# A change to a kernel

A Trainium2 kernel in raw Bass for eight cores. Each change is traced through the code before it is run; then its result is given, and at the end why.

## The inputs

From the reference program:

~~~python
kernel_name = 'mk_seq_preln_d1_jaxref_2048_523892'
def setup_inputs(seed: int = 0):
    np.random.seed(seed)
    _w = jnp.asarray
    def _L0_attn_setup():
        import jax, jax.numpy as jnp
        import numpy as np
        DIM = 2048
        N_HEAD = 16
        HEAD_DIM = DIM // N_HEAD
        key = jax.random.key(seed)
        k1, k2, k3 = jax.random.split(key, 3)
        B, N = (8, 4096)
        x = jax.random.normal(k1, (B, N, DIM), dtype=jnp.float32)
        w_qkv = jax.random.normal(k2, (3 * DIM, DIM), dtype=jnp.float32) * DIM ** (-0.5)
        w_proj = jax.random.normal(k3, (DIM, DIM), dtype=jnp.float32) * DIM ** (-0.5)
        return {'x': x, 'w_qkv': w_qkv, 'w_proj': w_proj}
    _L0_attn_in = _L0_attn_setup()
    def _L0_ffn_setup():
        import jax, jax.numpy as jnp
        import numpy as np
        LHS_BITS = 8
        RHS_BITS = 8
        def fake_quant(x, bits, axes):
            qmax = 2.0 ** (bits - 1) - 1.0
            amax = jnp.max(jnp.abs(x), axis=axes, keepdims=True)
            scale = jnp.where(amax > 0, amax / qmax, jnp.ones_like(amax))
            q = jnp.clip(jnp.round(x / scale), -qmax, qmax) * scale
            return x + jax.lax.stop_gradient(q - x)
        key = jax.random.key(seed)
        k1, k2, k3 = jax.random.split(key, 3)
        B, S, D, F = (4, 2048, 2048, 2048)
        x = jax.random.normal(k1, (B, S, D), dtype=jnp.float32)
        kernel = jax.random.normal(k2, (D, F), dtype=jnp.float32) * (1.0 / np.sqrt(D))
        bias = jax.random.normal(k3, (F,), dtype=jnp.float32) * 0.02
        return {'x': x, 'kernel': kernel, 'bias': bias}
    _L0_ffn_in = _L0_ffn_setup()
    _d = {
        "L0_attn_x": _L0_attn_in["x"],
        "L0_attn_w_qkv": _L0_attn_in["w_qkv"],
        "L0_attn_w_proj": _L0_attn_in["w_proj"],
        "L0_ffn_kernel": _L0_ffn_in["kernel"],
        "L0_ffn_bias": _L0_ffn_in["bias"],
    }
    _x0 = _d["L0_attn_x"]
    _d["L0_attn_x"] = jax.random.normal(jax.random.fold_in(jax.random.key(seed), 1), (1, 8192, 2048), dtype=_x0.dtype)
    del _x0
    return _d
~~~

## The kernel

This version passes the check below.

~~~python
import numpy as np
import ml_dtypes
import concourse.bass as bass
import concourse.mybir as mybir
from concourse.bass_utils import run_bass_kernel_spmd
BF = ml_dtypes.bfloat16
F32 = mybir.dt.float32
BF16 = mybir.dt.bfloat16
AF = mybir.ActivationFunctionType
ALU = mybir.AluOpType
AX = mybir.AxisListType
NL, D, H, HD, E = 1024, 2048, 16, 128, 6144
NT, NC, NE, NG = 8, 16, 48, 32
SCALE = float(HD) ** -0.5
EPS = 1e-5
GUARD = 1e-30
Q = 1.0 / 127.0
MAGIC = 12582912.0
NW = 6
HEADE = 4
TAILE = NW
PREP0, PREPN = 10, 4
JOBS = ([(e, 0) for e in range(HEADE)] + [(e, 1) for e in range(HEADE)]
        + [(e, h) for e in range(HEADE, NE - TAILE) for h in range(2)]
        + [(e, 0) for e in range(NE - TAILE, NE)]
        + [(e, 1) for e in range(NE - TAILE, NE)])
NJ = len(JOBS)
JIDX = {jb: j for j, jb in enumerate(JOBS)}
NQ = NJ - TAILE
P0 = TAILE
Y0 = P0 + 32
NS = Y0 + 32
L0, LP = P0 + 5, 6
SLOTB = (0, 1, 5)
def _qbank(j):
    if j >= NQ:
        return SLOTB[(j - NQ) % 3]
    return j % 5 if j < NQ - 10 else j % 3
QBANK = [_qbank(j) for j in range(NJ)]
QPREV = [max([i for i in range(j) if QBANK[i] == QBANK[j]], default=None)
         for j in range(NJ)]
def build_program():
    nc = bass.Bass("TRN2", target_bir_lowering=False)
    d_xatt = nc.dram_tensor("x_att", [NL, D], F32, kind="ExternalInput").ap()
    d_xres = nc.dram_tensor("x_res", [NL, D], F32, kind="ExternalInput").ap()
    d_wqkv = nc.dram_tensor("wqkv", [128 * NE, D], F32, kind="ExternalInput").ap()
    d_wp = nc.dram_tensor("wp", [512, 8192], F32, kind="ExternalInput").ap()
    d_wk = nc.dram_tensor("wk", [D, D], F32, kind="ExternalInput").ap()
    d_bias = nc.dram_tensor("bias", [1, D], F32, kind="ExternalInput").ap()
    d_ident = nc.dram_tensor("ident", [128, 128], BF16, kind="ExternalInput").ap()
    d_neg = nc.dram_tensor("neg", [128, 128], BF16, kind="ExternalInput").ap()
    d_out = nc.dram_tensor("out", [NL, D], F32, kind="ExternalOutput").ap()
    d_kq = nc.dram_tensor("kq_spill", [512, 8192], BF16).ap()
    d_bq = nc.dram_tensor("bq_spill", [1, D], F32).ap()
    BASE = 16640
    def A(name, shape, dt, offset):
        return nc.alloc_sbuf_tensor_at(name, shape, dt, offset=BASE + offset)
    aT = A("aT", [128, 16384], BF16, offset=0)
    qT = A("qT", [128, 16384], BF16, offset=32768)
    kT = A("kT", [128, 16384], BF16, offset=65536)
    vT = A("vT", [128, 16384], BF16, offset=98304)
    wpq = [A(f"wpq{u}", [128, 8192], BF16,
             offset=131072 + 16384 * u) for u in range(4)]
    wqb = [A(f"wqb{i}", [128, 2048], BF16, offset=180224 + 4096 * i)
           for i in range(NW)]
    Ebuf = [A(f"Ebuf{i}", [128, 512], BF16, offset=204800 + 1024 * i)
            for i in range(2)]
    aTT = [A(f"aTT{i}", [128, 512], BF16, offset=206848 + 1024 * i)
           for i in range(2)]
    ident = A("ident", [128, 128], BF16, offset=210944)
    neg = A("neg", [128, 128], BF16, offset=211200)
    cols = A("cols", [128, 312], F32, offset=211456)
    xbuf = [A(f"xbuf{t}", [128, 2048], F32,
              offset=(131072 + 8192 * t) if t < 6 else (65536 + 8192 * (t - 6)))
            for t in range(NT)]
    abuf = [A(f"abuf{i}", [128, 2048], BF16, offset=81920 + 4096 * i)
            for i in range(4)]
    wkf = [A(f"wkf{i}", [128, 2048], F32, offset=163840 + 8192 * i)
           for i in range(2)]
    kqr = [A(f"kqr{i}", [128, 2048], BF16, offset=155648 + 4096 * i)
           for i in range(2)]
    kM = A("kM", [128, 128], F32, offset=204800)
    kMT = A("kMT", [128, 128], F32, offset=205312)
    kE = A("kE", [128, 256], F32, offset=205824)
    kRow = A("kRow", [128, 256], F32, offset=206848)
    kSm = A("kSm", [128, 32], F32, offset=207872)
    sT = qT
    xqT = A("xqT", [128, 16384], BF16, offset=32768)
    xr = A("xr", [128, 16384], F32, offset=65536)
    kq = [A(f"kq{u}", [128, 8192], BF16,
            offset=16384 if u == 0 else 131072 + 16384 * (u - 1))
          for u in range(4)]
    V8 = [A(f"V8{i}", [128, 2048], BF16, offset=4096 * i) for i in range(2)]
    zb = A("zb", [128, 2048], F32, offset=8192)
    qx = A("qx", [128, 2048], BF16, offset=196608)
    bqb = A("bqb", [128, 2048], F32, offset=0)
    tt = [A(f"tt{i}", [128, 2048], F32, offset=180224 + 8192 * i)
          for i in range(2)]
    def cc(i, n=1):
        return cols[:, i:i + n]
    C_BN = [0, 24]
    C_BN2 = [48, 72]
    C_MV = [96 + 2 * t for t in range(8)]
    C_RS = [112 + t for t in range(8)]
    C_NB = [120 + t for t in range(8)]
    C_KA, C_KS, C_KR = 128, 129, 130
    C_NM = [164, 168]
    C_DEN = [180, 184]
    C_RD = [188, 192]
    C_MV2 = [196 + 2 * t for t in range(8)]
    C_NMU = [212 + t for t in range(8)]
    C_RS2 = [220 + t for t in range(8)]
    C_AM = [228 + t for t in range(8)]
    C_SC = [287 + t for t in range(8)]
    C_RR = [244 + t for t in range(8)]
    C_SX = [252 + t for t in range(8)]
    C_YM = [260, 262]
    C_SY = [268 + t for t in range(8)]
    C_RY = [276 + t for t in range(8)]
    C_EPS = 284
    C_NMG = 286
    pF = [nc.alloc_psum_tensor(f"pF{i}", [128, 512], F32) for i in range(6)]
    pH = [nc.alloc_psum_tensor(f"pH{i}", [128, 1024], BF16) for i in range(2)]
    sems, cnt = {}, {}
    def S_(name):
        if name not in sems:
            sems[name] = nc.semaphore(name).__enter__()
            cnt[name] = 0
        return sems[name]
    def inc(instr, name, k=1):
        h = S_(name)
        instr.then_inc(h, k)
        cnt[name] += k
        return (name, cnt[name])
    def wt(eng, handle):
        eng.wait_ge(S_(handle[0]), handle[1])
    def xr_half(b, h):
        c0 = 8192 * h + 1024 * b
        return xr[:, c0:c0 + 1024]
    def xr_quarter(b, u):
        c0 = 8192 * (u // 2) + 1024 * b + 512 * (u % 2)
        return xr[:, c0:c0 + 512]
    def xr_tile(b):
        return xr.rearrange("p (h b c) -> p b h c", h=2, b=8)[:, b, :, :]
    def halves(tile):
        return tile.rearrange("p (h c) -> p h c", h=2)
    def qkv_dst(e, h):
        T = (qT, kT, vT)[e // 16]
        return T.rearrange("p (x i t) -> p i x t", x=128, i=16, t=8)[
            :, e % 16, 64 * h:64 * h + 64, :]
    def qkv_src(j):
        return pF[QBANK[j]][:, :].rearrange("p (x t) -> p x t", x=64, t=8)
    def at_dst(t, hb):
        n0 = 128 * (t % 4)
        return aT.rearrange("p (h c n) -> p h c n", h=2, c=NC)[
            :, t // 4, 8 * hb:8 * hb + 8, n0:n0 + 128]
    def wait_job_evac(eng, j):
        if j % 2 == 0:
            eng.wait_ge(S_("qEvV"), j // 2 + 1)
        else:
            eng.wait_ge(S_("qEvS"), j // 2 + 1)
    with nc.Block() as blk:
        @blk.sync
        def _(sync):
            for t in range(NT):
                inc(sync.dma_start(xbuf[t][:, :],
                                   d_xatt[128 * t:128 * (t + 1), :]),
                    f"xL{t}", 16)
            sync.wait_ge(S_("qMM"), 3)
            inc(sync.dma_start(wkf[1][:, :], d_bias.partition_broadcast(128)),
                "bL", 16)
            inc(sync.dma_start(wkf[0][:, :], d_wk[0:128, :]), "kL0", 16)
            sync.wait_ge(S_("bQ"), 1)
            inc(sync.dma_start(d_bq[:, :], wkf[1][0:1, :]), "bSt", 16)
            sync.wait_ge(S_("bSt"), 16)
            inc(sync.dma_start(wkf[1][:, :], d_wk[128:256, :]), "kL1", 16)
            for ft in range(NC):
                sync.wait_ge(S_("kQ"), ft + 1)
                if ft + 2 < NC:
                    inc(sync.dma_start(
                        wkf[ft % 2][:, :],
                        d_wk[128 * (ft + 2):128 * (ft + 3), :]),
                        f"kL{ft % 2}", 16)
                u, f4 = ft // 4, ft % 4
                inc(sync.dma_start(
                    d_kq[128 * u:128 * (u + 1), 2048 * f4:2048 * (f4 + 1)],
                    kqr[ft % 2][:, :]), f"kSp{ft % 2}", 16)
            def v_transpose(b):
                if b == 0:
                    sync.wait_ge(S_("qEvV"), NQ // 2)
                    sync.wait_ge(S_("qEvS"), NQ // 2)
                elif b == 4:
                    sync.wait_ge(S_("qEvV"), NJ // 2)
                    sync.wait_ge(S_("qEvS"), NJ // 2)
                if b >= 2:
                    sync.wait_ge(S_("tO"), 4 * b - 4)
                inc(sync.dma_start_transpose(
                    V8[b % 2].rearrange("p (c n) -> p c n", c=NC),
                    vT[:, 2048 * b:2048 * (b + 1)]), f"vT{b}", 16)
            def l_transpose(b):
                sync.wait_ge(S_("lQ"), 2 * b + 2)
                inc(sync.dma_start_transpose(
                    xqT[:, 2048 * b:2048 * (b + 1)].rearrange(
                        "p (c n) -> p c n", c=NC), qx[:, :]), f"lT{b}", 16)
            def kq_load(u):
                if u == 0:
                    sync.wait_ge(S_("kSp0"), 128)
                    sync.wait_ge(S_("kSp1"), 128)
                    sync.wait_ge(S_("qMM"), NJ)
                else:
                    sync.wait_ge(S_("pMM"), 28 + u)
                inc(sync.dma_start(kq[u][:, :], d_kq[128 * u:128 * (u + 1), :]),
                    f"kqL{u}", 16)
            def out_store(k):
                sync.wait_ge(S_("yR"), k + 1)
                inc(sync.dma_start(
                    d_out[128 * k:128 * (k + 1), :].rearrange(
                        "p (h c) -> p h c", h=2), xr_tile(k)), "oS", 16)
            for b in range(5):
                v_transpose(b)
            kq_load(0)
            l_transpose(0)
            v_transpose(5)
            v_transpose(6)
            l_transpose(1)
            v_transpose(7)
            l_transpose(2)
            sync.wait_ge(S_("tO"), NG)
            inc(sync.dma_start(bqb[:, :], d_bq.partition_broadcast(128)),
                "bqL", 16)
            kq_load(1)
            l_transpose(3)
            kq_load(2)
            kq_load(3)
            l_transpose(4)
            out_store(0)
            l_transpose(5)
            out_store(1)
            l_transpose(6)
            out_store(2)
            out_store(3)
            l_transpose(7)
            for k in range(4, NT - 1):
                out_store(k)
            k = NT - 1
            for i, u in enumerate((3, 0, 2, 1)):
                sync.wait_ge(S_("yRq"), i + 1)
                inc(sync.dma_start(
                    d_out[128 * k:128 * (k + 1), 512 * u:512 * (u + 1)],
                    xr_quarter(k, u)), "oS", 16)
            sync.wait_ge(S_("oS"), 16 * (NT + 3))
        @blk.gpsimd
        def _(g):
            def wq_load(e):
                inc(g.dma_start(wqb[e % NW][:, :],
                                d_wqkv[128 * e:128 * (e + 1), :]),
                    f"wL{e % NW}", 16)
            def wp_load(u, i):
                inc(g.dma_start(wpq[u][:, 2048 * i:2048 * (i + 1)],
                                d_wp[128 * u:128 * (u + 1),
                                     2048 * i:2048 * (i + 1)]),
                    f"wpL{u}", 16)
            for e in range(NE):
                if e < 3:
                    g.wait_ge(S_(f"xL{2 * e + 2}"), 16)
                elif e == 3:
                    g.wait_ge(S_("xL7"), 16)
                if e >= NW:
                    g.wait_ge(S_("qMM"), JIDX[(e - NW, 1)] + 1)
                wq_load(e)
                if 36 <= e < 48:
                    u, i = (e - 36) // 4, (e - 36) % 4
                    if u == 1 and i == 2:
                        g.wait_ge(S_("kSp0"), 128)
                        g.wait_ge(S_("kSp1"), 128)
                    wp_load(u, i)
            for i in range(4):
                g.wait_ge(S_("qMM"), JIDX[(NE - TAILE + i, 1)] + 1)
                wp_load(3, i)
            tu = tt[(NT - 1) % 2][:, 1024:1536]
            g.wait_ge(S_("yS"), NT)
            h = inc(g.tensor_scalar(tu, tu, cc(C_RY[NT - 1]), MAGIC, ALU.mult,
                                    ALU.add), "gS")
            wt(g, h)
            inc(g.tensor_scalar(tu, tu, MAGIC, MAGIC, ALU.max, ALU.subtract),
                "yG")
        @blk.scalar
        def _(s):
            def norm(t):
                s.wait_ge(S_("aVar"), t + 1)
                h = inc(s.activation(cc(C_RS[t]), cc(C_MV[t] + 1), AF.Ln,
                                     bias=cc(C_EPS)), "sS")
                wt(s, h)
                h = inc(s.activation(cc(C_RS[t]), cc(C_RS[t]), AF.Exp,
                                     scale=-0.5), "sS")
                wt(s, h)
                s.wait_ge(S_("aMu"), t + 1)
                h = inc(s.mul(cc(C_NB[t]), cc(C_NB[t]), cc(C_RS[t])), "sS")
                wt(s, h)
                if t >= 4:
                    s.wait_ge(S_("aT"), 2 * (t - 3))
                inc(s.activation(abuf[t % 4][:, :], xbuf[t][:, :], AF.Identity,
                                 bias=cc(C_NB[t]), scale=cc(C_RS[t])), "aN")
            def at_evac(t):
                s.wait_ge(S_("aT"), 2 * t + 2)
                src = pH[1][:, :].rearrange("p (c n) -> p c n", c=8)
                inc(s.copy(at_dst(t, 1), src), "aEvS")
            def q_evac(j):
                e, h = JOBS[j]
                s.wait_ge(S_("qMM"), j + 1)
                if e < 16:
                    inc(s.activation(qkv_dst(e, h), qkv_src(j), AF.Copy,
                                     scale=SCALE), "qEvS")
                else:
                    inc(s.copy(qkv_dst(e, h), qkv_src(j)), "qEvS")
            def k_round(ft):
                s.wait_ge(S_("kSc"), ft + 1)
                inc(s.activation(wkf[ft % 2][:, :], wkf[ft % 2][:, :], AF.Copy,
                                 bias=MAGIC), "kZ")
            def exps(g):
                s.wait_ge(S_("vMx"), g + 1)
                if g >= 2:
                    s.wait_ge(S_("tA"), g - 1)
                for j in range(4):
                    cs = slice(128 * j, 128 * (j + 1))
                    i = s.activation(Ebuf[g % 2][:, cs], pF[3 + g % 2][:, cs],
                                     AF.Exp, bias=cc(C_NM[g % 2] + j),
                                     accum_out=cc(C_DEN[g % 2] + j))
                inc(i, "sEx")
            def xres_load(b):
                s.wait_ge(S_("tS"), 4 * b + 4)
                s.wait_ge(S_(f"vT{b}"), 16)
                inc(s.dma_start(
                    xr_tile(b), d_xres[128 * b:128 * (b + 1), :].rearrange(
                        "p (h c) -> p h c", h=2)), f"xrL{b}", 16)
            def att_evac(g):
                s.wait_ge(S_("tA"), g + 1)
                if g >= 2:
                    s.wait_ge(S_("tO"), g - 1)
                inc(s.copy(aTT[g % 2][:, :], pH[g % 2][:, 0:512]), "sAT")
            def st_evac(g):
                s.wait_ge(S_("tO"), g + 1)
                inc(s.copy(sT[:, 512 * g:512 * (g + 1)], pF[2][:, :]), "sSt")
            def l_center(b, h):
                cs = slice(1024 * h, 1024 * (h + 1))
                if h == 0:
                    s.wait_ge(S_("lMu"), b + 1)
                    if b >= 1:
                        s.wait_ge(S_("lQ"), 2 * b)
                inc(s.activation(zb[:, cs], xr_half(b, h), AF.Identity,
                                 bias=cc(C_NMU[b])), "lC")
            def l_rstd(b):
                h = inc(s.activation(cc(C_RS2[b]), cc(C_MV2[b] + 1), AF.Ln,
                                     bias=cc(C_EPS)), "sS")
                wt(s, h)
                inc(s.activation(cc(C_RS2[b]), cc(C_RS2[b]), AF.Exp,
                                 scale=-0.5), "lRs")
            def l_round(b, h):
                cs = slice(1024 * h, 1024 * (h + 1))
                if h == 0:
                    s.wait_ge(S_("lR"), b + 1)
                inc(s.activation(zb[:, cs], zb[:, cs], AF.Copy,
                                 bias=MAGIC, scale=cc(C_RR[b])), "lZ")
            def y_round(k):
                s.wait_ge(S_("yS"), k + 1)
                h = inc(s.activation(tt[k % 2][:, :], tt[k % 2][:, :], AF.Copy,
                                     bias=MAGIC, scale=cc(C_RY[k])), "sS")
                wt(s, h)
                inc(s.activation(tt[k % 2][:, :], tt[k % 2][:, :], AF.Relu,
                                 bias=cc(C_NMG)), "yZ")
            s.wait_ge(S_("vNmg"), 1)
            inc(s.dma_start(ident[:, :], d_ident[:, :]), "cL", 16)
            inc(s.dma_start(neg[:, :], d_neg[:, :]), "cL", 16)
            s.wait_ge(S_("aVar0"), 1)
            inc(s.activation(cc(C_EPS + 1), cc(C_EPS), AF.Ln), "sS")
            for t in range(4):
                norm(t)
                if t >= 1:
                    at_evac(t - 1)
            at_evac(3)
            for t in range(4, NT):
                norm(t)
                if t >= 5:
                    at_evac(t - 1)
            at_evac(NT - 1)
            for j in range(NQ):
                if j % 2 == 1:
                    q_evac(j)
                ft, ph = (j - PREP0) // PREPN, (j - PREP0) % PREPN
                if ph == 2 and 0 <= ft < NC:
                    k_round(ft)
            for sl in range(NS + 2):
                if sl >= 3 and sl - 3 < NG:
                    st_evac(sl - 3)
                if 1 <= sl <= TAILE and (NQ + sl - 1) % 2 == 1:
                    q_evac(NQ + sl - 1)
                if sl < NG:
                    exps(sl)
                if sl < NG and sl % 4 == 3:
                    xres_load(sl // 4)
                if 1 <= sl and sl - 1 < NG:
                    att_evac(sl - 1)
                b, r = (sl - L0) // LP, (sl - L0) % LP
                if 0 <= b < NT:
                    if r < 2:
                        l_center(b, r)
                    if r == 0:
                        l_rstd(b)
                    if 3 <= r < 5:
                        l_round(b, r - 3)
                r = sl - Y0 - 5
                if r >= 0 and r % 4 == 0 and r // 4 < NT - 1:
                    y_round(r // 4)
            k = NT - 1
            s.wait_ge(S_("yS"), NT)
            for u in range(2):
                cs = slice(512 * u, 512 * (u + 1))
                h = inc(s.activation(tt[k % 2][:, cs], tt[k % 2][:, cs], AF.Copy,
                                     bias=MAGIC, scale=cc(C_RY[k])), "sS")
                wt(s, h)
                inc(s.activation(tt[k % 2][:, cs], tt[k % 2][:, cs], AF.Relu,
                                 bias=cc(C_NMG)), "yQ")
        @blk.vector
        def _(v):
            def stats(t):
                v.wait_ge(S_(f"xL{t}"), 16)
                c0 = C_BN[t % 2]
                for q4 in range(4):
                    h = inc(v.bn_stats(cc(c0 + 6 * q4, 6),
                                       xbuf[t][:, 512 * q4:512 * (q4 + 1)]),
                            "vS")
                wt(v, h)
                h = inc(v.bn_aggr(cc(C_MV[t], 2), cc(c0, 24)), "aVar")
                wt(v, h)
                inc(v.tensor_scalar(cc(C_NB[t]), cc(C_MV[t]), -1.0, None,
                                    ALU.mult), "aMu")
            def at_evac(t):
                v.wait_ge(S_("aT"), 2 * t + 1)
                src = pH[0][:, :].rearrange("p (c n) -> p c n", c=8)
                inc(v.tensor_copy(at_dst(t, 0), src), "aEvV")
            def q_evac(j):
                e, h = JOBS[j]
                v.wait_ge(S_("qMM"), j + 1)
                if e < 16:
                    inc(v.tensor_scalar(qkv_dst(e, h), qkv_src(j), SCALE, None,
                                        ALU.mult), "qEvV")
                else:
                    inc(v.tensor_copy(qkv_dst(e, h), qkv_src(j)), "qEvV")
            def scale_of(amax, sc, rc, name):
                h = inc(v.tensor_scalar(sc, amax, Q, GUARD, ALU.mult, ALU.max),
                        "vS")
                wt(v, h)
                return inc(v.reciprocal(rc, sc), name)
            def bias_quant():
                v.wait_ge(S_("bL"), 16)
                h = inc(v.reduce_max(cc(C_KA), wkf[1][:, :], AX.X,
                                     apply_absolute_value=True), "vS")
                wt(v, h)
                h = scale_of(cc(C_KA), cc(C_KS), cc(C_KR), "vS")
                wt(v, h)
                h = inc(v.tensor_scalar(wkf[1][:, :], wkf[1][:, :],
                                        cc(C_KR), MAGIC, ALU.mult, ALU.add),
                        "vS")
                wt(v, h)
                inc(v.tensor_scalar(wkf[1][:, :], wkf[1][:, :], MAGIC,
                                    cc(C_KS), ALU.subtract, ALU.mult), "bQ")
            def k_scale(ft):
                v.wait_ge(S_(f"kL{ft % 2}"), 16 * (ft // 2 + 1))
                w3 = wkf[ft % 2].rearrange("p (c n) -> p n c", c=NC)
                h = inc(v.reduce_max(kM[:, :], w3, AX.X,
                                     apply_absolute_value=True), "vS")
                wt(v, h)
                h = inc(v.transpose(kMT[:, :], kM[:, :]), "vS")
                wt(v, h)
                h = inc(v.tensor_reduce(
                    kSm[:, 0:4], kMT.rearrange("p (j n) -> p j n", j=4), AX.X,
                    ALU.max), "vS")
                wt(v, h)
                for q in range(1, 4):
                    h = inc(v.tensor_copy(kSm[0:32, 4 * q:4 * q + 4],
                                          kSm[32 * q:32 * q + 32, 0:4]), "vS")
                wt(v, h)
                h = inc(v.tensor_reduce(
                    kSm[0:32, 16:20],
                    kSm[0:32, 0:16].rearrange("p (q j) -> p j q", q=4), AX.X,
                    ALU.max), "vS")
                wt(v, h)
                h = inc(v.tensor_scalar(kSm[0:32, 20:24], kSm[0:32, 16:20], Q,
                                        GUARD, ALU.mult, ALU.max), "vS")
                wt(v, h)
                h = inc(v.reciprocal(kSm[0:32, 24:28], kSm[0:32, 20:24]), "vS")
                wt(v, h)
                for q in range(1, 4):
                    h = inc(v.tensor_copy(kSm[32 * q:32 * q + 32, 20:28],
                                          kSm[0:32, 20:28]), "vS")
                wt(v, h)
                h = inc(v.tensor_copy(
                    kE.rearrange("p (j n) -> p j n", j=8),
                    kSm[:, 20:28].unsqueeze(2).broadcast_to([128, 8, 32])),
                    "vS")
                wt(v, h)
                return inc(v.transpose(kRow[:, :], kE[:, :]), "vS")
            def row_of(i):
                return kRow[:, 128 * i:128 * (i + 1)].unsqueeze(1).broadcast_to(
                    [128, NC, 128])
            def k_mult(ft, h):
                wt(v, h)
                w3 = wkf[ft % 2].rearrange("p (c n) -> p c n", c=NC)
                inc(v.tensor_tensor(w3, w3, row_of(1), ALU.mult), "kSc")
            def k_quant(ft):
                v.wait_ge(S_("kZ"), ft + 1)
                if ft >= 2:
                    v.wait_ge(S_(f"kSp{ft % 2}"), 16 * (ft // 2))
                inc(v.scalar_tensor_tensor(
                    kqr[ft % 2].rearrange("p (c n) -> p c n", c=NC),
                    wkf[ft % 2].rearrange("p (c n) -> p c n", c=NC), MAGIC,
                    row_of(0), ALU.subtract, ALU.mult), "kQ")
            def row_max(g):
                v.wait_ge(S_("tS"), g + 1)
                inc(v.tensor_reduce(
                    cc(C_NM[g % 2], 4),
                    pF[3 + g % 2].rearrange("p (j n) -> p j n", j=4), AX.X,
                    ALU.max, negate=True), "vMx")
            def a_norm(g):
                v.wait_ge(S_("sEx"), g + 1)
                h = inc(v.reciprocal(cc(C_RD[g % 2], 4), cc(C_DEN[g % 2], 4)),
                        "vS")
                wt(v, h)
                e3 = Ebuf[g % 2].rearrange("p (j n) -> p j n", j=4)
                rb = cc(C_RD[g % 2], 4).unsqueeze(2).broadcast_to([128, 4, 128])
                inc(v.tensor_tensor(e3, e3, rb, ALU.mult), "vNm")
            def p_evac(b, u):
                v.wait_ge(S_("pMM"), 4 * b + u + 1)
                if u == 0:
                    v.wait_ge(S_(f"xrL{b}"), 16)
                xq4 = xr_quarter(b, u)
                h = inc(v.tensor_tensor(xq4, pF[SLOTB[(P0 + 4 * b + u) % 3]][:, :], xq4,
                                        ALU.add), "pEv")
                wt(v, h)
                return inc(v.bn_stats(cc(C_BN2[b % 2] + 6 * u, 6), xq4), "vS")
            def l_mean(b, h):
                wt(v, h)
                h = inc(v.bn_aggr(cc(C_MV2[b], 2), cc(C_BN2[b % 2], 24)), "vS")
                wt(v, h)
                inc(v.tensor_scalar(cc(C_NMU[b]), cc(C_MV2[b]), -1.0, None,
                                    ALU.mult), "lMu")
            def l_max(b, h):
                cs = slice(1024 * h, 1024 * (h + 1))
                v.wait_ge(S_("lC"), 2 * b + h + 1)
                return inc(v.reduce_max(cc(C_AM[b] + 8 * h), zb[:, cs], AX.X,
                                        apply_absolute_value=True), "vS")
            def l_scale(b, h0, h1):
                wt(v, h0)
                wt(v, h1)
                h = inc(v.tensor_tensor(cc(C_AM[b]), cc(C_AM[b]),
                                        cc(C_AM[b] + 8), ALU.max), "vS")
                wt(v, h)
                scale_of(cc(C_AM[b]), cc(C_SC[b]), cc(C_RR[b]), "lR")
                v.wait_ge(S_("lRs"), b + 1)
                inc(v.tensor_tensor(cc(C_SX[b]), cc(C_SC[b]), cc(C_RS2[b]),
                                    ALU.mult), "lSx")
            def l_quant(b, h):
                cs = slice(1024 * h, 1024 * (h + 1))
                v.wait_ge(S_("lZ"), 2 * b + h + 1)
                if b >= 1 and h == 0:
                    v.wait_ge(S_(f"lT{b - 1}"), 16)
                inc(v.tensor_scalar(qx[:, cs], zb[:, cs], MAGIC, None,
                                    ALU.subtract), "lQ")
            def y_evac(k, u):
                v.wait_ge(S_("yMM"), 4 * k + u + 1)
                if u == 0:
                    v.wait_ge(S_("lSx"), k + 1)
                if k == 0 and u == 0:
                    v.wait_ge(S_("bqL"), 16)
                cs = slice(512 * u, 512 * (u + 1))
                return inc(v.scalar_tensor_tensor(
                    tt[k % 2][:, cs], pF[(4 * k + u) % 4][:, :], cc(C_SX[k]),
                    bqb[:, cs], ALU.mult, ALU.add), "yEv")
            def y_scale(k, h):
                wt(v, h)
                h = inc(v.reduce_max(cc(C_YM[k % 2]), tt[k % 2][:, :], AX.X),
                        "vS")
                wt(v, h)
                scale_of(cc(C_YM[k % 2]), cc(C_SY[k]), cc(C_RY[k]), "yS")
            def y_add(k):
                v.wait_ge(S_("yZ"), k + 1)
                inc(v.scalar_tensor_tensor(xr_tile(k), halves(tt[k % 2]),
                                           cc(C_SY[k]), xr_tile(k), ALU.mult,
                                           ALU.add), "yR")
            inc(v.memset(cc(C_EPS), EPS), "aVar0")
            inc(v.memset(cc(C_NMG), -MAGIC), "vNmg")
            stats(0)
            for t in range(1, 4):
                stats(t)
                at_evac(t - 1)
            at_evac(3)
            stats(4)
            for t in range(5, NT):
                stats(t)
                at_evac(t - 1)
            at_evac(NT - 1)
            for j in range(NQ):
                if j % 2 == 0:
                    q_evac(j)
                if j == PREP0 - 4:
                    bias_quant()
                ft, ph = (j - PREP0) // PREPN, (j - PREP0) % PREPN
                if ph == 0 and 0 <= ft < NC:
                    h_ks = k_scale(ft)
                if ph == 1 and 0 <= ft < NC:
                    k_mult(ft, h_ks)
                if ph == 3 and 0 <= ft < NC:
                    k_quant(ft)
            for sl in range(NS + 1):
                if sl < NG:
                    row_max(sl)
                f = sl - 1
                if 0 <= f < TAILE and (NQ + f) % 2 == 0:
                    q_evac(NQ + f)
                if P0 <= f < Y0:
                    b, u = (f - P0) // 4, (f - P0) % 4
                    h_bn = p_evac(b, u)
                    if u == 3:
                        l_mean(b, h_bn)
                if Y0 <= f < NS - 1:
                    k, u = (f - Y0) // 4, (f - Y0) % 4
                    h_ev = y_evac(k, u)
                    if u == 3 and k < NT - 1:
                        y_scale(k, h_ev)
                    if k == NT - 1 and u >= 1:
                        if u == 1:
                            wt(v, h_ev)
                            h_y0 = inc(v.reduce_max(
                                cc(C_YM[k % 2] + 1), tt[k % 2][:, 0:1024], AX.X),
                                "vS")
                        if u == 2:
                            wt(v, h_ev)
                            h_y1 = inc(v.reduce_max(
                                cc(C_YM[k % 2] + 2), tt[k % 2][:, 1024:1536],
                                AX.X), "vS")
                if sl < NG:
                    a_norm(sl)
                b, r = (sl - L0) // LP, (sl - L0) % LP
                if 0 <= b < NT:
                    if r == 1:
                        h_l0 = l_max(b, 0)
                    elif r == 2:
                        l_scale(b, h_l0, l_max(b, 1))
                    elif r >= 4:
                        l_quant(b, r - 4)
                r = sl - Y0 - 7
                if r >= 0 and r % 4 == 0 and r // 4 < NT - 2:
                    y_add(r // 4)
                if sl == NS - 2:
                    y_add(NT - 2)
            k = NT - 1
            for h2 in range(2):
                v.wait_ge(S_("yMM"), 4 * NT + h2)
                cs = slice(1536 + 256 * h2, 1792 + 256 * h2)
                h_ev = inc(v.scalar_tensor_tensor(
                    tt[k % 2][:, cs], pF[3 + h2][:, 0:256], cc(C_SX[k]),
                    bqb[:, cs], ALU.mult, ALU.add), "yEv")
                wt(v, h_ev)
                h_y2 = inc(v.reduce_max(cc(C_YM[k % 2] + 3 + h2),
                                        tt[k % 2][:, cs], AX.X), "vS")
            wt(v, h_y2)
            h = inc(v.reduce_max(cc(C_YM[k % 2]), cc(C_YM[k % 2] + 1, 4), AX.X),
                    "vS")
            wt(v, h)
            wt(v, scale_of(cc(C_YM[k % 2]), cc(C_SY[k]), cc(C_RY[k]), "yS"))
            for u in (3, 0, 2, 1):
                cs = slice(512 * u, 512 * (u + 1))
                tu = tt[k % 2][:, cs]
                if u == 2:
                    v.wait_ge(S_("yG"), 1)
                elif u == 3:
                    h = inc(v.tensor_scalar(tu, tu, cc(C_RY[k]), MAGIC, ALU.mult,
                                            ALU.add), "vS")
                    wt(v, h)
                    h = inc(v.tensor_scalar(tu, tu, MAGIC, MAGIC, ALU.max,
                                            ALU.subtract), "vS")
                    wt(v, h)
                else:
                    v.wait_ge(S_("yQ"), u + 1)
                xq4 = xr_quarter(k, u)
                inc(v.scalar_tensor_tensor(xq4, tu, cc(C_SY[k]), xq4, ALU.mult,
                                           ALU.add), "yRq")
        @blk.tensor
        def _(tn):
            def a_transpose(t):
                tn.wait_ge(S_("aN"), t + 1)
                for hb in range(2):
                    if t >= 1:
                        tn.wait_ge(S_("aEvV" if hb == 0 else "aEvS"), t)
                    for j in range(8):
                        c = 8 * hb + j
                        tr = tn.transpose(pH[hb][:, 128 * j:128 * (j + 1)],
                                          abuf[t % 4][:, 128 * c:128 * (c + 1)],
                                          ident[:, :])
                    inc(tr, "aT")
            def q_part(j, c0, c1):
                e, h = JOBS[j]
                if c0 == 0:
                    if h == 0:
                        tn.wait_ge(S_(f"wL{e % NW}"), 16 * (e // NW + 1))
                    if QPREV[j] is not None:
                        wait_job_evac(tn, QPREV[j])
                for c in range(c0, c1):
                    mm = tn.matmul(pF[QBANK[j]][:, :],
                                   wqb[e % NW][:, 128 * c:128 * (c + 1)],
                                   aT[:, 8192 * h + 512 * c:
                                      8192 * h + 512 * (c + 1)],
                                   start=(c == 0), stop=(c == NC - 1))
                if c1 == NC:
                    inc(mm, "qMM")
            def scores(g):
                if g == 0:
                    tn.wait_ge(S_("qEvV"), NQ // 2)
                    tn.wait_ge(S_("qEvS"), NQ // 2)
                if g == 16:
                    tn.wait_ge(S_("qEvV"), NJ // 2)
                    tn.wait_ge(S_("qEvS"), NJ // 2)
                if g >= 2:
                    tn.wait_ge(S_("sEx"), g - 1)
                for j in range(4):
                    out = pF[3 + g % 2][:, 128 * j:128 * (j + 1)]
                    c0 = 512 * g + 128 * j
                    tn.matmul(out, ident[:, :], neg[:, :], start=True, stop=False)
                    mm = tn.matmul(out, qT[:, c0:c0 + 128], kT[:, c0:c0 + 128],
                                   start=False, stop=True)
                inc(mm, "tS")
            def a_transp(g):
                tn.wait_ge(S_("vNm"), g + 1)
                if g >= 2:
                    tn.wait_ge(S_("sAT"), g - 1)
                for j in range(4):
                    tr = tn.transpose(pH[g % 2][:, 128 * j:128 * (j + 1)],
                                      Ebuf[g % 2][:, 128 * j:128 * (j + 1)],
                                      ident[:, :])
                inc(tr, "tA")
            def av(g):
                tn.wait_ge(S_("sAT"), g + 1)
                if g % 4 == 0:
                    tn.wait_ge(S_(f"vT{g // 4}"), 16)
                if g >= 1:
                    tn.wait_ge(S_("sSt"), g)
                for j in range(4):
                    cs = slice(128 * j, 128 * (j + 1))
                    c0 = 512 * (g % 4) + 128 * j
                    mm = tn.matmul(pF[2][:, cs],
                                   V8[(g // 4) % 2][:, c0:c0 + 128],
                                   aTT[g % 2][:, cs], start=True, stop=True)
                inc(mm, "tO")
            def p_part(b, u, c0, c1):
                f = P0 + 4 * b + u
                if c0 == 0:
                    if u == 0:
                        tn.wait_ge(S_("sSt"), 4 * b + 3)
                    if b == 0:
                        tn.wait_ge(S_(f"wpL{u}"), 64)
                    if f - 3 < P0:
                        wait_job_evac(tn, NQ + f - 3)
                    else:
                        tn.wait_ge(S_("pEv"), f - 3 - P0 + 1)
                for m in range(c0, c1):
                    if u == 0 and m == 12:
                        tn.wait_ge(S_("sSt"), 4 * b + 4)
                    mm = tn.matmul(pF[SLOTB[f % 3]][:, :],
                                   sT[:, 2048 * b + 128 * m:
                                      2048 * b + 128 * (m + 1)],
                                   wpq[u][:, 512 * m:512 * (m + 1)],
                                   start=(m == 0), stop=(m == NC - 1))
                if c1 == NC:
                    inc(mm, "pMM")
            def y_part(k, u, c0, c1):
                y = 4 * k + u
                if c0 == 0:
                    if u == 0:
                        tn.wait_ge(S_(f"lT{k}"), 16)
                    if k == 0:
                        tn.wait_ge(S_(f"kqL{u}"), 16)
                    if y == 0:
                        tn.wait_ge(S_("pEv"), 32)
                        tn.wait_ge(S_("sSt"), NG)
                        tn.wait_ge(S_("sEx"), NG)
                    if y >= 4:
                        tn.wait_ge(S_("yEv"), y - 3)
                w = kq[u].rearrange("p (f c n) -> p c f n", f=4, c=NC, n=128)
                for c in range(c0, c1):
                    mm = tn.matmul(pF[y % 4][:, :],
                                   xqT[:, 2048 * k + 128 * c:
                                       2048 * k + 128 * (c + 1)],
                                   w[:, c, :, :],
                                   start=(c == 0), stop=(c == NC - 1))
                if c1 == NC:
                    inc(mm, "yMM")
            def y_last():
                k, u = NT - 1, 3
                w = kq[u].rearrange("p (f c n) -> p c f n", f=4, c=NC, n=128)
                for h in range(2):
                    if h == 0:
                        tn.wait_ge(S_("yEv"), 4 * NT - 4)
                    else:
                        tn.wait_ge(S_("sEx"), NG)
                    for c in range(NC):
                        mm = tn.matmul(pF[3 + h][:, 0:256],
                                       xqT[:, 2048 * k + 128 * c:
                                           2048 * k + 128 * (c + 1)],
                                       w[:, c, 2 * h:2 * h + 2, :],
                                       start=(c == 0), stop=(c == NC - 1))
                    inc(mm, "yMM")
            def warm(n):
                for i in range(n):
                    tn.matmul(pF[5][:, 0:128], ident[:, :], neg[:, :],
                              start=True, stop=True)
            tn.wait_ge(S_("cL"), 32)
            warm(64)
            for t in range(4):
                a_transpose(t)
                warm(32 if t < 3 else 4)
            for j in range(NQ):
                if j == 0 or j == HEADE:
                    tn.wait_ge(S_("aEvV"), 4 if j == 0 else NT)
                q_part(j, 0, 8)
                if j == 0 or j == HEADE:
                    tn.wait_ge(S_("aEvS"), 4 if j == 0 else NT)
                q_part(j, 8, NC)
                if j < 4:
                    a_transpose(4 + j)
            for sl in range(NS):
                if sl < NG:
                    scores(sl)
                for half in range(2):
                    c0, c1 = 8 * half, 8 * half + 8
                    if sl < P0:
                        q_part(NQ + sl, c0, c1)
                    elif sl < Y0:
                        p_part((sl - P0) // 4, (sl - P0) % 4, c0, c1)
                    elif sl < NS - 1:
                        y_part((sl - Y0) // 4, (sl - Y0) % 4, c0, c1)
                    elif half == 0:
                        y_last()
                    if half == 0 and 1 <= sl <= NG:
                        a_transp(sl - 1)
                    if half == 1 and 2 <= sl <= NG + 1:
                        av(sl - 2)
    return nc
_CACHE = {}
def _host_inputs(L0_attn_x, L0_attn_w_qkv, L0_attn_w_proj, L0_ffn_kernel,
                 L0_ffn_bias):
    x = np.ascontiguousarray(np.asarray(L0_attn_x, dtype=np.float32)[0])
    Wqkv = np.asarray(L0_attn_w_qkv, dtype=np.float32)
    Wqkv = np.ascontiguousarray(
        Wqkv.reshape(NE, 128, NC, 128).transpose(0, 3, 2, 1)).reshape(128 * NE, D)
    Wp = np.asarray(L0_attn_w_proj, dtype=np.float32).reshape(4, 512, NC, 128)
    Wp = np.ascontiguousarray(Wp.transpose(0, 3, 2, 1)).reshape(512, 8192)
    Wk = np.asarray(L0_ffn_kernel, dtype=np.float32).reshape(NC, 128, NC, 128)
    Wk = np.ascontiguousarray(Wk.transpose(2, 1, 0, 3)).reshape(D, D)
    biasr = np.ascontiguousarray(
        np.asarray(L0_ffn_bias, dtype=np.float32).reshape(1, D))
    ident = np.eye(128, dtype=np.float32).astype(BF)
    m = np.full((128, 128), -1e30, dtype=np.float32)
    for t in range(8):
        m[t::8, t::8] = 0.0
    neg = m.astype(BF)
    a8 = np.arange(8)
    a16 = np.arange(16)
    toks = (128 * a8[:, None, None] + a16[None, :, None]
            + 16 * a8[None, None, :]).reshape(-1)
    in_maps, rows_all = [], []
    for k in range(8):
        rows = (a16[None, :, None] * 512 + 64 * k + 8 * a8[:, None, None]
                + a8[None, None, :]).reshape(-1)
        rows_all.append(rows)
        in_maps.append({
            "x_att": np.ascontiguousarray(x[1024 * k + toks]),
            "x_res": np.ascontiguousarray(x[rows]),
            "wqkv": Wqkv, "wp": Wp, "wk": Wk, "bias": biasr,
            "ident": ident, "neg": neg,
        })
    return in_maps, rows_all
def kernel(L0_attn_x, L0_attn_w_qkv, L0_attn_w_proj, L0_ffn_kernel, L0_ffn_bias):
    in_maps, rows_all = _host_inputs(L0_attn_x, L0_attn_w_qkv, L0_attn_w_proj,
                                     L0_ffn_kernel, L0_ffn_bias)
    if "p" not in _CACHE:
        _CACHE["p"] = build_program()
    res = run_bass_kernel_spmd(_CACHE["p"], in_maps, core_ids=list(range(8)))
    out = np.empty((1, 8192, 2048), dtype=np.float32)
    for k in range(8):
        out[0, rows_all[k]] = res.results[k]["out"]
    return out
~~~

## The check

Each version is built for the chip and then run in the instruction-level simulator with its race detector on. The run must end, and the outputs must be finite and agree with the reference within bounds. A version can fail by a data race, a semaphore race, a deadlock, NaN or inf, wrong values, a read of memory that it has not written, or a refusal by the build. The simulator fills memory that was never written with NaN and refuses most reads of bytes that still belong to an earlier tile.

## Change 1, to the kernel above

~~~diff
--- before.py
+++ after.py
@@ -35,7 +35,9 @@
 def _qbank(j):
     if j >= NQ:
         return SLOTB[(j - NQ) % 3]
-    return j % 5 if j < NQ - 10 else j % 3
+    if j < 2 * HEADE:
+        return 4 + j % 2 if j < HEADE else j - HEADE
+    return (j - 4) % 5 if j < NQ - 10 else j % 3
 QBANK = [_qbank(j) for j in range(NJ)]
 QPREV = [max([i for i in range(j) if QBANK[i] == QBANK[j]], default=None)
          for j in range(NJ)]
@@ -166,7 +168,7 @@
                 inc(sync.dma_start(xbuf[t][:, :],
                                    d_xatt[128 * t:128 * (t + 1), :]),
                     f"xL{t}", 16)
-            sync.wait_ge(S_("qMM"), 3)
+            sync.wait_ge(S_("qMM"), 4)
             inc(sync.dma_start(wkf[1][:, :], d_bias.partition_broadcast(128)),
                 "bL", 16)
             inc(sync.dma_start(wkf[0][:, :], d_wk[0:128, :]), "kL0", 16)
@@ -261,10 +263,8 @@
                                      2048 * i:2048 * (i + 1)]),
                     f"wpL{u}", 16)
             for e in range(NE):
-                if e < 3:
-                    g.wait_ge(S_(f"xL{2 * e + 2}"), 16)
-                elif e == 3:
-                    g.wait_ge(S_("xL7"), 16)
+                if e < 5:
+                    g.wait_ge(S_(f"xL{e + 2}"), 16)
                 if e >= NW:
                     g.wait_ge(S_("qMM"), JIDX[(e - NW, 1)] + 1)
                 wq_load(e)
@@ -378,12 +378,13 @@
                 if t >= 1:
                     at_evac(t - 1)
             at_evac(3)
+            norm(4)
+            q_evac(1)
             for t in range(4, NT):
-                norm(t)
-                if t >= 5:
-                    at_evac(t - 1)
-            at_evac(NT - 1)
-            for j in range(NQ):
+                at_evac(t)
+                if t < NT - 1:
+                    norm(t + 1)
+            for j in range(3, NQ):
                 if j % 2 == 1:
                     q_evac(j)
                 ft, ph = (j - PREP0) // PREPN, (j - PREP0) % PREPN
@@ -595,11 +596,16 @@
                 at_evac(t - 1)
             at_evac(3)
             stats(4)
-            for t in range(5, NT):
-                stats(t)
-                at_evac(t - 1)
-            at_evac(NT - 1)
-            for j in range(NQ):
+            q_evac(0)
+            stats(5)
+            at_evac(4)
+            stats(6)
+            at_evac(5)
+            q_evac(2)
+            stats(7)
+            at_evac(6)
+            at_evac(7)
+            for j in range(4, NQ):
                 if j % 2 == 0:
                     q_evac(j)
                 if j == PREP0 - 4:
@@ -713,6 +719,21 @@
                                    start=(c == 0), stop=(c == NC - 1))
                 if c1 == NC:
                     inc(mm, "qMM")
+            def q_tiles(j, t0, t1):
+                e, h = JOBS[j]
+                tn.wait_ge(S_(f"wL{e % NW}"), 16)
+                if t0 == 0 and QPREV[j] is not None:
+                    wait_job_evac(tn, QPREV[j])
+                tn.wait_ge(S_("aEvV"), 4 * h + t1)
+                tn.wait_ge(S_("aEvS"), 4 * h + t1)
+                for c in range(NC):
+                    c0 = 8192 * h + 512 * c
+                    mm = tn.matmul(pF[QBANK[j]][:, 128 * t0:128 * t1],
+                                   wqb[e % NW][:, 128 * c:128 * (c + 1)],
+                                   aT[:, c0 + 128 * t0:c0 + 128 * t1],
+                                   start=(c == 0), stop=(c == NC - 1))
+                if t1 == 4:
+                    inc(mm, "qMM")
             def scores(g):
                 if g == 0:
                     tn.wait_ge(S_("qEvV"), NQ // 2)
@@ -815,18 +836,31 @@
                               start=True, stop=True)
             tn.wait_ge(S_("cL"), 32)
             warm(64)
-            for t in range(4):
+            for t in range(3):
                 a_transpose(t)
-                warm(32 if t < 3 else 4)
-            for j in range(NQ):
-                if j == 0 or j == HEADE:
-                    tn.wait_ge(S_("aEvV"), 4 if j == 0 else NT)
-                q_part(j, 0, 8)
-                if j == 0 or j == HEADE:
-                    tn.wait_ge(S_("aEvS"), 4 if j == 0 else NT)
-                q_part(j, 8, NC)
-                if j < 4:
-                    a_transpose(4 + j)
+                if t < 2:
+                    warm(32)
+            q_tiles(0, 0, 3)
+            a_transpose(3)
+            q_tiles(0, 3, 4)
+            q_tiles(1, 0, 4)
+            a_transpose(4)
+            for e in range(2):
+                q_tiles(HEADE + e, 0, 1)
+            q_tiles(2, 0, 4)
+            q_tiles(HEADE + 2, 0, 1)
+            a_transpose(5)
+            for e in range(3):
+                q_tiles(HEADE + e, 1, 2)
+            q_tiles(3, 0, 4)
+            q_tiles(HEADE + 3, 0, 1)
+            q_tiles(HEADE + 3, 1, 2)
+            for t in range(2, 4):
+                a_transpose(4 + t)
+                for e in range(4):
+                    q_tiles(HEADE + e, t, t + 1)
+            for j in range(2 * HEADE, NQ):
+                q_part(j, 0, NC)
             for sl in range(NS):
                 if sl < NG:
                     scores(sl)
~~~

### Trace

1. Hunks in order.
 - `_qbank`: jobs 0-3 take banks 4,5,4,5; jobs 4-7 take 0,1,2,3; jobs 8-79 take `(j-4)%5`.
 - Sync: the wait before the `wkf` loads goes from `qMM` 3 to 4.
 - Gpsimd: weight loads e=0..4 wait on `xL2`..`xL6`; the `xL7` wait goes.
 - Scalar: `q_evac(1)` moves in after `norm(4)`, and the at_evac/norm order changes; the job loop starts at 3.
 - Vector: `q_evac(0)` and `q_evac(2)` move in among stats/at_evac; the job loop starts at 4.
 - Tensor: new `q_tiles`, which writes 128-column slices of a bank.
 - Tensor prologue: jobs 0-7 are issued by `q_tiles`, and the rest by `q_part(j, 0, NC)`.

2. Banks and `QPREV`. Jobs 0-3: 4,5,4,5, so `QPREV[2]=0` and `QPREV[3]=1`. Jobs 4-7 have None. Job 8 is bank 4 (prev 2), 9 is bank 0 (prev 4), 10 bank 1 (prev 5), 12 bank 3 (prev 7), 13 bank 4 (prev 8). NQ=90. Job 79 is 75%5=0; job 80 is bank 2 (prev 76), 81 bank 0 (prev 79), 82 bank 1 (prev 75). Tail job 90 is bank 0 (prev 87), 91 bank 1 (prev 88), 92 bank 5 (prev 3, `qEvS` >= 2). Banks 3 and 4 are last used by jobs 77 and 78, and `scores(0)` waits for 45 on both evacuation semaphores. Every reuse has its wait.

3. Does `qMM` still count jobs in order? `q_tiles` increments only if `t1 == 4`. The issue order with increments is job 0 (second call) 1, job 1 2, job 2 3, job 3 4, then in the pass t=3 jobs 4,5,6,7 give 5,6,7,8. The partial calls on 4-7 give none. The Trainium skill's TensorE page says MATMULs start and complete in program order, so `qMM >= j+1` means job j is whole.

4. Do split groups damage one another? Job 0 writes columns 0:384 through c=15, then 384:512 with a new `start=(c == 0)`. Job 4 does four slices of bank 0, with banks 1, 2, 4 and 5 worked between. The PSUM page says `first_mm` clears bits over the whole bank but not data, and that the danger is two groups open at once in one bank. Each call runs all 16 c before another slice of that bank begins, so finished columns keep their sums. Closed.

5. Operand indices. `aT` is (h, c, n=512) and `at_dst` puts tile t at n0=128*(t%4) in half t//4. `q_tiles(4+e, t, t+1)` reads `8192 + 512c + 128t`, which is tile 4+t; its wait is `4*h+t1` = 5+t on both evacuation semaphores. For job 0, t1=3 waits 3, then 4. `JOBS[HEADE+e]` is (e,1), so the weights are `wqb[e]`. The output slice is 128 or 384 columns, within one bank.

6. Is there a cycle over PE, scalar and vector?
 - PE: transposes 0-2, then `aEvV/aEvS` >= 3. Vector gives it after `stats(3)`, scalar after `norm(3)`; neither needs PE beyond transpose 2.
 - Transpose 3 needs `aN` 4 and evacuations 3. Then 4 evacuations, giving `qMM` 1 and 2.
 - Scalar's `norm(4)` needs `aT` >= 2, and its `q_evac(1)` needs `qMM` 2. PE reaches 2 before transpose 4 and needs nothing later from scalar. Vector: `stats(4)`, `q_evac(0)` at `qMM` 1, `stats(5)`, `at_evac(4)`.
 - PE: transpose 4 needs `aN` 5, available. Jobs 4 and 5 slice 0 need evacuations 5, from both `at_evac(4)`. Job 2 needs `qEvV` 1, already passed. Job 6 slice 0 follows.
 - Transpose 5 needs `aN` 6: scalar does `norm(5)` after `at_evac(4)`. Slices 1 need 6: vector does `stats(6)`, `at_evac(5)`, before its `q_evac(2)`; scalar does `at_evac(5)` next.
 - Job 3 needs `qEvS` 1, which is `q_evac(1)`. Vector's `q_evac(2)` needs `qMM` 3, already issued before transpose 5.
 - Transpose 6 needs `aN` 7 (`norm(6)`); slices 2 need 7. Transpose 7 needs `aN` 8; slices 3 need 8. Vector has `stats(7)`, `at_evac(6)`, `at_evac(7)`; scalar alternates to the same end.
 No instruction waits on one behind it.

7. Evacuation counts. Vector issues 0, 2, 4, ...; scalar issues 1, 3, 5, .... So `j // 2 + 1` in `wait_job_evac` still names the right job, and the totals of 45 and 48 remain. `bias_quant` at j=6 and the k work from j=10 all lie in the shortened ranges (vector from 4, scalar `k_round(0)` at 12).

8. PSUM bank conflicts in the prologue. Vector reads bank 4 (job 0) while PE may write bank 5 and pH; the next write to bank 4 is job 2 behind `qEvV` 1. Scalar reads bank 5 (job 1) while PE may go on to pH; job 3 waits `qEvS` 1. Job 8 into bank 4 waits `qEvV` 2, which is job 2. `warm` uses bank 5 only before job 1, on the same engine, and is not called later. pH is guarded by `aEv` >= t as written in `a_transpose`.

9. Does the early `wkf` load overwrite `xbuf4` or `xbuf5`? `wkf[0]` at 163840 is xbuf4 and `wkf[1]` at 172032 is xbuf5. The load waits `qMM` 4, which is job 3. PE issues job 3 after `a_transpose(5)`, which waited `aN` 6; `norm(5)` had waited `aVar` 6, after the statistics read. So both reads of both buffers are complete. With the old value 3, job 2 would come before transpose 5 in the new order; the hunk moves the threshold accordingly.

10. Weight buffers and the dropped `xL7` wait. `wqb` covers 180224-204800; `xbuf` covers 131072-180224 and 65536-81920, so the removed waits guarded no bytes. Reload e=6 into `wqb[0]` waits `qMM` 5, which is the last slice of job 4, the final reader; e=7 waits 6, e=8 7, e=9 8. The `wL{e}` >= 16 waits of `q_tiles` all precede those reloads. Job 8 = (4,0) still waits `wL4` in `q_part`.

11. Early writes to `qT` by `q_evac(0..3)`: bytes 32768-65536 hold no live tile then. `kT` (over xbuf6/7 and abuf) is first written by job 32, long after `aN` 8 and transpose 7 were passed by PE. `q_part` for j >= 8 lost its `aEvV/aEvS` waits on NT, but the same PE queue waited for 8 on both in the t=3 slices. The first `kqr` write at j=13 lands on xbuf3 bytes, whose reads finished before `aN` 4.

12. Weighing. No count, order or bank came out wrong. The riskiest new access is the piecewise fill of one bank with several start flags while other jobs interleave; it is closed by each `q_tiles` call running `for c in range(NC)` to the end, and by `if t1 == 4` holding back `qMM`. The next riskiest, the DMA over xbuf5, is closed by `sync.wait_ge(S_("qMM"), 4)`. The forecast is a pass.

Verdict before the run: it passes the check (chance of passing: 93 in 100).

### Result

The version passed the check. It also gave the right result on a Trainium2 chip.

## Why change 1 passed

A near version failed with a data race:

~~~text
RaceCondition: Single-core race (core 0)
WRITE(wkf1_77) without proper synchronization with prior op READ(xbuf5_69) which is Activation instruction #33, but this WRITE is only synchronized with Activation instructions through #29. The current op is SDMA packets on HWDGE queue of SP (qSPDynamicHW) engines 0,1,2,3,4,5,6,7,8,9,10,11,12,13,14,15 (#8 on engine 0).
Prior Instruction I-428 : ACT Activation out=[dt.bfloat16@abuf1_73_set:[[2048, 128], [1, 2048]]] in=[dt.float32@xbuf5_69_set:[[2048, 128], [1, 2048]], dt.float32@cols_63_set+125:[[312, 128], [1, 1]], dt.float32@cols_63_set+117:[[312, 128], [1, 1]], 0] func=ActivationFunctionType.Identity  update:S[aN]++1
[cut]
~~~

From that version to this one:

~~~diff
--- before.py
+++ after.py
@@ -169,5 +169,5 @@
                                    d_xatt[128 * t:128 * (t + 1), :]),
                     f"xL{t}", 16)
-            sync.wait_ge(S_("qMM"), 3)
+            sync.wait_ge(S_("qMM"), 4)
             inc(sync.dma_start(wkf[1][:, :], d_bias.partition_broadcast(128)),
                 "bL", 16)
~~~

The easiest place to break is memory shared between the attention input and the quantizer. `wkf[1]` and `xbuf[5]` both start at offset 172032, and `norm(5)` reads `xbuf[5]`. In the new PE order job 2, `q_tiles(2, 0, 4)`, is issued before `a_transpose(5)`, and job 3 after it. So `qMM` 4 implies that PE passed `tn.wait_ge(S_("aN"), t + 1)` with t=5, and therefore that `norm(5)` is complete. `qMM` 3 implies only `aN` 5 and five scalar evacuations.

The near version keeps `sync.wait_ge(S_("qMM"), 3)`. Its message names the write to `wkf1` against the Activation read of `xbuf5` into `abuf1` with `cols` +125 and +117, which are `C_NB[5]` and `C_RS[5]`: the last instruction of `norm(5)`, #33. The write is ordered only through #29, which by count is `at_evac(4)`, the last scalar work that PE had waited for before job 2 (the first slices of jobs 4 and 5 wait for `aEvS` 5; job 2 itself waits only for 4); `norm(5)` is the next four activations. The rule, every engine's read of the bytes known complete before a DMA overwrites them (here by waits that reach the DMA through PE), comes from the code and the message.

The sliced fills hold because each call runs all 16 chunks of its columns before another slice of that bank starts. The PSUM page says `first_mm` clears bits, not data. `if t1 == 4` keeps the evacuation from an unfinished bank.

The trace in hindsight. The forecast was right. Step 9 decided it: it placed `wkf[1]` on xbuf5, tied `qMM` 4 to `aN` 6, and said that the old value 3 would come before transpose 5, which is the near version's race. Step 4 is false in "with banks 1, 2, 4 and 5 worked between": job 7 also fills bank 3 between slices of job 4, so the banks are 1, 2, 3, 4 and 5. Its conclusion stands. Step 5 is false in "The output slice is 128 or 384 columns": jobs 1, 2 and 3 are issued as `q_tiles(j, 0, 4)` and write all 512 columns, which is still one bank. The pass settles, for the simulator, the absence of a cycle in step 6 and the bank guards in step 8; the correct chip result supports the sliced fills of step 4 on trn2.

To carry over. When jobs are reordered around the transposes on PE, recheck every wait on their shared counter that another queue uses to free a buffer: find which `aN` value that count now implies, and compare it with the last reader of the bytes overwritten.
